# A change to a kernel

A Trainium2 kernel in raw Bass. Each change is traced through the code before it is run; then its result is given, and at the end why.

## The inputs

From the reference program:

~~~python
kernel_name = 'mk_prb_d1_jaxref_r4_c44b06'
~~~

The reference program's inputs, by name, type and shape:

~~~text
L0_attn_x: float32 [2, 2048, 256]
L0_attn_W_Q: float32 [16, 64, 256]
L0_attn_b_Q: float32 [16, 64]
L0_attn_W_K: float32 [16, 64, 256]
L0_attn_b_K: float32 [16, 64]
L0_attn_W_V: float32 [16, 64, 256]
L0_attn_b_V: float32 [16, 64]
L0_attn_W_O: float32 [16, 256, 64]
L0_attn_b_O: float32 [256]
L0_ffn_router_weight: float32 [32, 256]
L0_ffn_e_score_correction_bias: float32 [32]
L0_ffn_gate_up_proj: float32 [32, 256, 256]
L0_ffn_down_proj: float32 [32, 256, 128]
L0_ffn_shared_gate: float32 [512, 256]
L0_ffn_shared_up: float32 [512, 256]
L0_ffn_shared_down: float32 [256, 512]
~~~

## The kernel

This version passes the check below. Parts that the changes do not touch are left out, as marked.

~~~python
from contextlib import ExitStack
import concourse.bass as bass
from concourse import mybir
F32 = mybir.dt.float32
F32R = mybir.dt.float32r
BF16 = mybir.dt.bfloat16
U32 = mybir.dt.uint32
ALU = mybir.AluOpType
ACT = mybir.ActivationFunctionType
AX = mybir.AxisListType
P = 128
B, T, D = 2, 2048, 256
# ... lines 13 to 15 left out
H, DH = 16, 64
E, K = 32, 8
I, SI = 128, 512
CAP = 512
LIMIT, SCALE, EPS = 7.0, 2.5, 1e-5
CH = 512
# ... lines 22 to 24 left out
SLOTS = E * CAP
def wait_pos(eng, sem, value):
    if not isinstance(value, int) or value > 0:
        eng.wait_ge(sem, value)
def wait_apart(eng, sem, value, passed):
    if isinstance(value, int):
        wait_pos(eng, sem, value)
    else:
        eng.wait_ge(sem, value)
        eng.sem_inc(passed, 1)
class Memory:
    def __init__(self, nc, stack, tag):
        self.nc, self.stack, self.tag = nc, stack, tag
    def sb(self, name, shape, dt=F32):
        return self.stack.enter_context(self.nc.sbuf_tensor(f"{self.tag}_{name}", shape, dt))
    def ps(self, name, shape, dt=F32):
        return self.stack.enter_context(self.nc.psum_tensor(f"{self.tag}_{name}", shape, dt))
    def sem(self, name):
        return self.stack.enter_context(self.nc.semaphore(f"{self.tag}_{name}"))
    def sems(self, name, n):
        return [self.sem(f"{name}{i}") for i in range(n)]
def project_and_route(nc, io, scr, keep, ahead):
    with ExitStack() as stack:
        m = Memory(nc, stack, "pr")
        ps = m.ps("ps", [P, 8, CH])
# ... lines 50 to 79 left out
        earlier = m.sb("earlier", [P, P], BF16)
# ... lines 81 to 130 left out
        sp_waits, pool_waits = m.sem("sp_waits"), m.sem("pool_waits")
        block = stack.enter_context(nc.Block())
        XG = NT // 4
# ... lines 134 to 142 left out
        def _(sp):
# ... lines 144 to 162 left out
            sp.dma_start(scr["ye"][SLOTS:SLOTS + P, :], zeros[:, 0:D]).then_inc(zero_stored, 16)
            def store_qk(c):
                for n, u, is_key, pair in qk_units(c):
                    dst = scr["k"].rearrange("(x a) t -> a x t", a=2) if is_key else scr["q"]
                    wait_apart(sp, qk_lo, n + 1, sp_waits)
# ... lines 168 to 176 left out
            with sp.Fori(0, NC) as c:
                wait_apart(sp, base_done, c + 1, sp_waits)
                sp.dma_start(scr["base"][:, bass.ds(c * TPC, TPC), :], base[:, :, :]).then_inc(base_stored, 16)
            with sp.Fori(ROUTED, NC) as c:
                store_qk(c)
            for t in range(NT):
                for half in range(2):
                    n = 2 * t + half
                    wait_apart(sp, v_summed, n + 1, sp_waits)
# ... lines 186 to 188 left out
            for q in range(2):
                sp.wait_ge(scattered[q], NT // 2 * K * 16)
            for e in range(2):
                load_expert(sp, io, scr, ahead, e, e)
            for n in range(4):
                sp.wait_ge(qk_stored[n], NC * H // 4 * 32)
# ... lines 195 to 199 left out
        def _(pool):
            ident = keep["ident"]
# ... lines 202 to 212 left out
            for g in range(4):
                tiles = slice(g * XG, (g + 1) * XG)
                wait_apart(pool, moments_done, g + 1, pool_waits)
                nc.gpsimd.tensor_scalar(veps[:, tiles], moments[:, tiles, 1], EPS, None, ALU.add
                                        ).then_inc(pool_step, 1)
                wait_apart(pool, pool_step, g + 2, pool_waits)
# ... lines 219 to 227 left out
            def scatter(i):
                for q in range(2):
                    wait_apart(pool, scattered[q], i * (K * 16), pool_waits)
                    nc.gpsimd.tensor_copy(stage_i[:, q, :], keep["index"][:, bass.ds(2 * i + q, 1), :]
                                          .rearrange("p a k -> p (a k)"))
                    nc.gpsimd.tensor_copy(stage_x[:, q, :], xn[:, bass.ds(2 * i + q, 1), :]
                                          .rearrange("p a d -> p (a d)")).then_inc(staged, 1)
                    wait_apart(pool, staged, 2 * i + q + 1, pool_waits)
                    for k in range(K):
                        nc.gpsimd.indirect_dma_start(
                            out=scr["xbuf"][:, :],
                            out_offset=bass.IndirectOffsetOnAxis(ap=stage_i[:, q, k:k + 1], axis=0),
                            in_=stage_x[:, q, :], in_offset=None,
                            bounds_check=SLOTS - 1, oob_is_err=False).then_inc(scattered[q], 16)
# ... lines 242 to 244 left out
            for q in range(2):
                pool.wait_ge(scattered[q], NT // 2 * K * 16)
        @block.scalar
        def _(act):
# ... lines 249 to 253 left out
            for c in range(NC):
                for n in (2 * c, 2 * c + 1):
                    act.wait_ge(xt_ready, n + 1)
                    nc.scalar.copy(xnT[:, n % 2, c * CH:(c + 1) * CH], ps[:, n % 4, :]).then_inc(xnT_done, 1)
# ... lines 258 to 260 left out
            for half in range(2):
                act.wait_ge(scores_turned, (half + 1) * NC // 2)
                nc.scalar.copy(score[:, half * 16:half * 16 + 16, :],
                               ps[:, 4 + half, :].rearrange("p (t e) -> p t e", e=E)).then_inc(score_done, 1)
# ... lines 265 to 285 left out
        def _(dve):
            nc.vector.memset(zeros, 0.0).then_inc(zero_made, 1)
            for g in range(4):
                tiles = range(g * XG, (g + 1) * XG)
# ... lines 290 to 352 left out
            rows = ta[:, 0:K, :].rearrange("p k e -> p (k e)")
            flat = top[:, :, :].rearrange("p t k -> p (t k)")
            link(nc.vector.tensor_scalar(rows, flat, 0.0, float(SLOTS + 1), ALU.is_equal, ALU.mult))
            nc.vector.scalar_tensor_tensor(out=keep["index"][:, :, :].rearrange("p t k -> p (t k)"), in0=rows,
                                           scalar=-1.0, in1=flat, op0=ALU.add, op1=ALU.add
                                           ).then_inc(index_done, 1)
# ... lines 359 to 363 left out
                nc.vector.tensor_reduce(keep["gain"][:, :, k:k + 1], tb[:, :, :], AX.X, ALU.add)
            def shared(c):
                for u in range(4):
# ... lines 367 to 369 left out
                    nc.vector.tensor_tensor(hid[:, u, :], silu_g[:, u % 2, :], ps[:, 2 * (u % 2) + 1, :],
                                            ALU.mult).then_inc(hid_done, 1)
# ... lines 372 to 381 left out
            dve.wait_ge(qk_lo, ROUTED * H)
# ... lines 383 to 389 left out
            for u in range(4):
                dve.wait_ge(qk_stored[u], NC * H // 4 * 32)
            for n in range(2 * NT):
                dve.wait_ge(v_ready, n + 1)
                wait_pos(dve, v_stored[n % 4], (n // 4) * 16)
                nc.vector.tensor_tensor(v_rows[:, n % 4, :], ps[:, n % 4, :],
                                        bv[:, (n % 2) * 512:(n % 2 + 1) * 512], ALU.add).then_inc(v_summed, 1)
        @block.tensor
        def _(pe):
# ... lines 399 to 431 left out
            def counts():
                pe.wait_ge(mask_done, 1)
                for h in range(2):
                    nc.tensor.matmul(ps[:, h, :], earlier[:, :], maskb[:, h * 512:(h + 1) * 512],
                                     start=True, stop=True)
                    last = nc.tensor.matmul(ps[:, 2 + h, :], onesb[:, :], maskb[:, h * 512:(h + 1) * 512],
# ... lines 438 to 441 left out
            def qk(c):
                for n, u, is_key, pair in qk_units(c):
                    w = wk if is_key else wq
                    wait_pos(pe, qk_lo, n - 3)
                    for k in range(DK):
                        last = nc.tensor.matmul(ps[:, 4 + u % 4, :], w[:, k, pair * P:(pair + 1) * P],
                                                xnT[:, k, bass.ds(c * CH, CH)],
                                                start=(k == 0), stop=(k == DK - 1))
                    last.then_inc(qk_ready, 1)
                    if isinstance(c, int) and n == COUNTS_AT:
                        counts()
            def gate_up(c, u):
                wait_pos(pe, hid_done, c * 4 + u - 1)
                for bank, w in ((2 * (u % 2), wg), (2 * (u % 2) + 1, wu)):
                    for k in range(DK):
                        last = nc.tensor.matmul(ps[:, bank, :], w[:, k, u * P:(u + 1) * P],
                                                xnT[:, k, bass.ds(c * CH, CH)],
                                                start=(k == 0), stop=(k == DK - 1))
                last.then_inc(gu_ready, 1)
            def shared(c, following):
                for u in range(1, 4):
                    gate_up(c, u)
                if following:
# ... lines 465 to 467 left out
                for j in range(TPC):
                    for u in range(4):
                        last = nc.tensor.matmul(ps[:, 4 + j // 2, (j % 2) * D:(j % 2 + 1) * D],
# ... lines 471 to 477 left out
            pe.wait_ge(qk_lo, ROUTED * H)
            shared(0, True)
            with pe.Fori(1, NC - 1) as c:
# ... lines 481 to 483 left out
            with pe.Fori(ROUTED, NC) as c:
                qk(c)
            for n in range(2 * NT):
                t, half = n // 2, n % 2
                wait_pos(pe, v_summed, n - 3)
                for k in range(DK):
                    last = nc.tensor.matmul(ps[:, n % 4, :], xnT[:, k, t * P:(t + 1) * P],
                                            wv[:, k, half * 512:(half + 1) * 512],
                                            start=(k == 0), stop=(k == DK - 1))
                last.then_inc(v_ready, 1)
def load_expert(sp, io, scr, ahead, e, q):
    sp.dma_start(ahead["xe"][:, q, :, :], scr["xbuf"][bass.ds(e * CAP, CAP), :]
                 .rearrange("(t p) d -> p t d", p=P)).then_inc(ahead["loaded"][q], 16)
    sp.dma_start(ahead["gu"][:, q, :, :], io["gu"][bass.ds(e, 1), :, :, :]
                 .rearrange("a p k o -> p (a k) o")).then_inc(ahead["loaded"][q], 16)
    sp.dma_start(ahead["dn"][:, q, :], io["dn"][bass.ds(e, 1), :, :]
                 .rearrange("a p d -> p (a d)")).then_inc(ahead["loaded"][q], 16)
def run_experts(nc, io, scr, keep, ahead, start):
    with ExitStack() as stack:
        m = Memory(nc, stack, "ex")
        ps = m.ps("ps", [P, 8, CH])
        CT = CAP // P
        xe, gu, dn, loaded = (ahead[name] for name in ("xe", "gu", "dn", "loaded"))
# ... lines 507 to 509 left out
        silu_g = m.sb("silu_g", [P, 2, CAP])
        hid = m.sb("hid", [P, 2, CAP])
        dn_old = m.sb("dn_old", [P, 2, D])
        ye = m.sb("ye", [P, 2, CT, D])
        turned = m.sem("turned")
        xeT_done = m.sem("xeT_done")
        gu_ready = m.sem("gu_ready")
        gate_done = m.sem("gate_done")
        up_done = m.sem("up_done")
        silu_done = m.sem("silu_done")
        hid_done = m.sem("hid_done")
        dn_kept = m.sem("dn_kept")
        down_ready = m.sem("down_ready")
        ye_done = m.sem("ye_done")
        stored = m.sems("stored", 2)
        sp_waits, pool_waits = m.sem("sp_waits"), m.sem("pool_waits")
        block = stack.enter_context(nc.Block())
        @block.sync
        def _(sp):
            def load(i):
                for q in range(2):
                    e = 2 * i + q
                    wait_apart(sp, turned, 2 * i + q - 1, sp_waits)
# ... lines 533 to 539 stand in the diff
        @block.gpsimd
        def _(pool):
            def store(i):
                for q in range(2):
                    e = 2 * i + q
                    wait_apart(pool, ye_done, 2 * i + q + 1, pool_waits)
                    pool.dma_start(scr["ye"][bass.ds(e * CAP, CAP), :].rearrange("(t p) d -> p t d", p=P),
                                   ye[:, q, :, :]).then_inc(stored[q], 16)
            with pool.Fori(0, E // 2) as i:
                store(i)
            for q in range(2):
                pool.wait_ge(stored[q], E // 2 * 16)
        @block.scalar
        def _(act):
            def turn(i, q):
                n = 2 * i + q
                act.wait_ge(turned, n + 1)
                nc.scalar.copy(xeT[:, q, :, :], ps[:, 0:2, :]).then_inc(xeT_done, 1)
            def down(i, q):
                n = 2 * i + q
                act.wait_ge(down_ready, n + 1)
                wait_pos(act, stored[q], i * 16)
                nc.scalar.copy(ye[:, q, :, :].rearrange("p t d -> p (t d)"),
                               ps[:, 2:4, :].rearrange("p b c -> p (b c)")).then_inc(ye_done, 1)
# ... lines 564 to 567 left out
            for q in range(2):
                turn(0, q)
                silu(0, q)
            def both(i):
                for q in range(2):
                    turn(i, q)
# ... lines 574 to 576 left out
            with act.Fori(2, E // 2) as i:
# ... lines 578 to 581 left out
        def _(dve):
            def hidden(i):
                for q in range(2):
# ... lines 585 to 588 left out
                    nc.vector.tensor_scalar(gate[:, q, :], ps[:, 4 + 2 * q, :], LIMIT, None, ALU.min
                                            ).then_inc(gate_done, 1)
                    nc.vector.tensor_scalar(up[:, q, :], ps[:, 5 + 2 * q, :], LIMIT, -LIMIT, ALU.min, ALU.max
# ... lines 592 to 594 left out
                    nc.vector.tensor_tensor(hid[:, q, :], silu_g[:, q, :], up[:, q, :], ALU.mult
                                            ).then_inc(hid_done, 1)
            hidden(0)
            with dve.Fori(1, E // 2) as i:
                hidden(i)
        @block.tensor
        def _(pe):
            def turn(i, q):
                pe.wait_ge(loaded[q], i * 48 + 48)
                wait_pos(pe, xeT_done, 2 * i + q)
                for k in range(DK):
                    for t in range(CT):
                        last = nc.tensor.transpose(ps[:, k, t * P:(t + 1) * P],
                                                   xe[:, q, t, k * P:(k + 1) * P], keep["ident"][:, :])
                last.then_inc(turned, 1)
            def gate_up(i, q):
# ... lines 611 to 613 left out
                for side in range(2):
                    for k in range(DK):
                        last = nc.tensor.matmul(ps[:, 4 + 2 * q + side, :], gu[:, q, k, side * I:(side + 1) * I],
                                                xeT[:, q, k, :], start=(k == 0), stop=(k == DK - 1))
                last.then_inc(gu_ready, 1)
            def down(i, q):
                n = 2 * i + q
                pe.wait_ge(hid_done, n + 1)
                pe.wait_ge(dn_kept, n + 1)
                wait_pos(pe, ye_done, n)
                for t in range(CT):
                    last = nc.tensor.matmul(ps[:, 2 + t // 2, (t % 2) * D:(t % 2 + 1) * D],
                                            hid[:, q, t * P:(t + 1) * P], dn_old[:, q, :], start=True, stop=True)
                last.then_inc(down_ready, 1)
            for q in range(2):
                turn(0, q)
                gate_up(0, q)
            def both(i):
                for q in range(2):
                    turn(i, q)
                    down(i - 1, q)
                    gate_up(i, q)
            both(1)
            with pe.Fori(2, E // 2) as i:
                both(i)
            for q in range(2):
                down(E // 2 - 1, q)
GT = 4
# ... lines 642 to 666 stand in the diff
        m = Memory(nc, stack, "at")
        ps = m.ps("ps", [P, 8, CH])
        q_hh, q_ll, k_hl, q_loaded, k_loaded = (start[name] for name in ("q_hh", "q_ll", "k_hl",
# ... lines 670 to 676 stand in the diff
        turned_sb = m.sb("turned_sb", [P, 2, TURNED, QD, GT, 32])
        acc = m.sb("acc", [P, TILES, D])
        half_max = m.sb("half_max", [P, 2, 2])
        neg_max = m.sb("neg_max", [P, 2])
        half_sum = m.sb("half_sum", [P, TILES, 2])
        total = m.sb("total", [P, TILES])
        inv = m.sb("inv", [P, TILES])
        g_index = m.sb("g_index", [P, K], U32)
# ... lines 685 to 691 stand in the diff
        late_scored = m.sem("late_scored")
        max_step = m.sem("max_step")
        max_done = m.sem("max_done")
        early_exp = m.sem("early_exp")
        late_exp = m.sem("late_exp")
        blocks_done = m.sem("blocks_done")
        exchanged = m.sems("exchanged", 2)
        diag_done = m.sem("diag_done")
        turned = m.sem("turned")
        copied = m.sem("copied")
        pv_done = m.sem("pv_done")
        oT_done = m.sem("oT_done")
        sum_step = m.sem("sum_step")
        inv_done = m.sem("inv_done")
        projected = m.sem("projected")
        scaled = m.sem("scaled")
        added = m.sem("added")
        base_loaded = m.sems("base_loaded", 4)
        first_stored = m.sems("first_stored", 4)
        out_stored = m.sem("out_stored")
        g_staged = m.sem("g_staged")
        gathered = m.sems("gathered", 2)
        g_scaled = m.sem("g_scaled")
        g_added = m.sem("g_added")
# ... lines 716 to 722 stand in the diff
                back = [(s - 1) // GT, (s - PV_LAG) // GT, (s - OUT_LAG) // GT]
# ... lines 724 to 756 stand in the diff
        def _(sp):
            def next_q(b, h, g):
# ... lines 759 to 768 stand in the diff
                sp.dma_start(v[:, first:end, :],
# ... lines 770 to 776 stand in the diff
                group = (b * H + h) * GROUPS + g
                wait_apart(sp, pv_done, GT * (group - 1), sp_waits)
# ... lines 779 to 819 stand in the diff
        @block.gpsimd
        def _(pool):
            def row(k):
                return rows_first[:, k, :] if k < K // 2 else rows_last[:, k - K // 2, :]
            def load_base(b, t):
# ... lines 825 to 910 stand in the diff
                    banks, done = LATE, late_scored
                for u, bank in enumerate(range(*banks)):
                    c = 2 * half + u
                    for q, first in ((q_hh, True), (q_ll, False)):
                        last = nc.tensor.matmul(ps[:, bank, :], q[:, g % 2, j * P:(j + 1) * P],
                                                k_hl[:, side, c * CH:(c + 1) * CH],
# ... lines 917 to 986 stand in the diff
                nc.scalar.activation(prob[:, i % 2, half * 1024:(half + 1) * 1024],
                                     ps[:, banks[0]:banks[1], :].rearrange("p b c -> p (b c)"),
# ... lines 989 to 1024 stand in the diff
            def maximum(s, half):
                i, tile = s["s"], s["tile"]
                dve.wait_ge(late_scored if half else early_scored, tile + 1)
                banks = LATE if half else EARLY[i % 2]
                nc.vector.tensor_reduce(half_max[:, i % 2, half:half + 1], ps[:, banks[0]:banks[1], :],
                                        AX.XY, ALU.max).then_inc(max_step, 1)
                if half == 1:
                    dve.wait_ge(max_step, 2 * tile + 2)
                    wait_pos(dve, early_exp, tile - 1)
                    nc.vector.tensor_scalar(neg_max[:, i % 2:i % 2 + 1], half_max[:, i % 2, 0:1],
                                            half_max[:, i % 2, 1:2], -(DH ** -0.5), ALU.max, ALU.mult
                                            ).then_inc(max_done, 1)
            def turn_blocks(s):
                group, parity, j = s["turn"]
                g = (s["s"] - 1) // GT % GROUPS
                back = 1 if s["s"] == 0 else 0
                dve.wait_ge(early_exp, s["tile"])
                if j == 0:
                    wait_pos(dve, exchanged[parity], exchanges(s["head"] - back, g) - QD * (QD - 1) * 16)
                    wait_pos(dve, diag_done, QD * (group - 1))
                nc.vector.transpose(blocks[:, parity, :, j, :, :].rearrange("p c t k -> p t c k"),
                                    prob[:, (s["s"] - 1) % 2, 0:MOVED * P].rearrange("p (t c k) -> p t c k", c=QD, k=32)
                                    ).then_inc(blocks_done, 1)
            def body(b, h, s):
                if s["scores"]:
                    maximum(s, 0)
                    maximum(s, 1)
                if s["turn"]:
                    turn_blocks(s)
                if s["pv"] and s["pv"][2] == 0:
                    group, g, _ = s["pv"]
                    tiles = slice(g * GT, (g + 1) * GT)
                    dve.wait_ge(early_exp, GT * (group + 1))
                    nc.vector.tensor_tensor(total[:, tiles], half_sum[:, tiles, 0], half_sum[:, tiles, 1], ALU.add
                                            ).then_inc(sum_step, 1)
                    dve.wait_ge(sum_step, group + 1)
                    nc.vector.reciprocal(inv[:, tiles], total[:, tiles]).then_inc(inv_done, 1)
            over_heads(dve, body)
def build(nc, io):
    scr = {
        "xbuf": nc.dram_tensor("xbuf", (SLOTS, D), F32, kind="Internal").ap(),
        "ye": nc.dram_tensor("ye", (SLOTS + P, D), F32, kind="Internal").ap(),
        "q": nc.dram_tensor("q_parts", (2, H * DH, TOK), F32, kind="Internal").ap(),
        "k": nc.dram_tensor("k_parts", (H * P, TOK), F32, kind="Internal").ap(),
        "v": nc.dram_tensor("v_rows", (H, P, NT, DH), F32, kind="Internal").ap(),
        "base": nc.dram_tensor("base", (P, NT, D), F32, kind="Internal").ap(),
    }
    with ExitStack() as stack:
        m = Memory(nc, stack, "keep")
        keep = {
            "ident": m.sb("ident", [P, P]),
            "index": m.sb("index", [P, NT, K], U32),
            "gain": m.sb("gain", [P, NT, K]),
        }
        with ExitStack() as across:
            n = Memory(nc, across, "ahead")
            ahead = {
                "xe": n.sb("xe", [P, 2, CAP // P, D]),
                "gu": n.sb("gu", [P, 2, DK, 2 * I]),
                "dn": n.sb("dn", [P, 2, D]),
                "loaded": n.sems("loaded", 2),
            }
            project_and_route(nc, io, scr, keep, ahead)
            start = {
                "q_hh": n.sb("q_hh", [P, 2, CH], F32R),
                "q_ll": n.sb("q_ll", [P, 2, CH], F32R),
                "k_hl": n.sb("k_hl", [P, 2, T], F32R),
                "q_loaded": n.sems("q_loaded", 2),
                "k_loaded": n.sems("k_loaded", 2),
            }
            run_experts(nc, io, scr, keep, ahead, start)
            attend(nc, io, scr, keep, ahead, start)
def kernel(**inputs):
# ... lines 1098 to 1101 left out
    def halves(w):
        return w.T.reshape(DK, P, -1).transpose(1, 0, 2)
    wo = a["L0_attn_W_O"].transpose(0, 2, 1)
    gu = a["L0_ffn_gate_up_proj"].transpose(0, 2, 1).reshape(E, DK, P, 2 * I)
    laid = {
        "x": a["L0_attn_x"].reshape(TOK, D),
        "wq": halves(a["L0_attn_W_Q"].reshape(H * DH, D)),
        "wk": halves(a["L0_attn_W_K"].reshape(H * DH, D)),
        "wv": halves(a["L0_attn_W_V"].reshape(H * DH, D)),
        "bq": a["L0_attn_b_Q"].reshape(H // 2, P).T,
        "bk": a["L0_attn_b_K"].reshape(H // 2, P).T,
        "bv": a["L0_attn_b_V"].reshape(H * DH),
        "bo": a["L0_attn_b_O"],
        "wo": np.concatenate([wo, wo], axis=1),
# ... lines 1116 to 1133 left out
~~~

## The check

Each version is built for the chip and then run in the instruction-level simulator with its race detector on. The run must end, and the outputs must be finite and agree with the reference within bounds. A version can fail by a data race, a semaphore race, a deadlock, NaN or inf, wrong values, a read of memory that it has not written, or a refusal by the build. The simulator fills memory that was never written with NaN and refuses most reads of bytes that still belong to an earlier tile.

## Change 1, to the kernel above

~~~diff
--- before.py
+++ after.py
@@ -533,7 +533,8 @@
                     wait_apart(sp, gu_ready, 2 * i + q - 1, sp_waits)
                     wait_apart(sp, dn_kept, 2 * i + q - 1, sp_waits)
                     load_expert(sp, io, scr, ahead, e, q)
-            load_k(sp, scr, start, 0, 0, 0)
+            for part in range(2):
+                load_k(sp, scr, start, 0, 0, 0, part)
             load_q(sp, scr, start, 0, 0, 0)
             with sp.Fori(1, E // 2) as i:
                 load(i)
@@ -642,25 +643,25 @@
 TILES = T // P
 GROUPS = TILES // GT
 QD = P // 32
-MOVED = 13
+MOVED = 12
 TURNED = NS - MOVED
 PV_LAG = 2 * GT
 OUT_LAG = 3 * GT + 1
-LAST = OUT_LAG + TILES - 1
-GQ = GT // 2
-PV_PLACES = ((13, 16), (0, 5), (5, 9), (9, 13))
+LAST = OUT_LAG + TILES
+PV_PLACES = ((12, 16), (0, 4), (4, 8), (8, 12))
 ACROSS = (0, 2, 1, 3)
 EARLY = ((0, 2), (4, 6))
 LATE = (2, 4)
-PV_BANK = 6
-UPPER = ((2, 0), (3, 1), (2, 1), (3, 0), (2, 3), (3, 2))
+PV_BANK, TURN_BANK = 6, 7
 def load_q(sp, scr, start, b, h, g):
     for part, dst in ((0, start["q_hh"]), (1, start["q_ll"])):
         src = scr["q"][part, bass.ds(h * DH, DH), b * T + g * CH:b * T + (g + 1) * CH]
         sp.dma_start(dst[:, g % 2, :].bitcast(F32), src.unsqueeze(1).to_broadcast([DH, 2, CH])
                      ).then_inc(start["q_loaded"][g % 2], 16)
-def load_k(sp, scr, start, b, h, side):
-    sp.dma_start(start["k_hl"][:, side, :].bitcast(F32), scr["k"][bass.ds(h * P, P), b * T:(b + 1) * T]
+def load_k(sp, scr, start, b, h, side, part):
+    keys = slice(part * T // 2, (part + 1) * T // 2)
+    sp.dma_start(start["k_hl"][:, side, keys].bitcast(F32),
+                 scr["k"][bass.ds(h * P, P), b * T + part * T // 2:b * T + (part + 1) * T // 2]
                  ).then_inc(start["k_loaded"][side], 16)
 def attend(nc, io, scr, keep, ahead, start):
     with ExitStack() as stack:
@@ -670,7 +671,7 @@
                                                                          "q_loaded", "k_loaded"))
         v = m.sb("v", [P, NS, DH])
         wo = ahead["dn"]
-        oT = ahead["xe"][:, 0, :, :].rearrange("p t d -> p (t d)").rearrange("p (g c) -> p g c", c=CH)[:, :, 0:GQ * P]
+        oT = ahead["xe"][:, 0, :, :].rearrange("p t d -> p (t d)").rearrange("p (g c) -> p g c", c=CH)
         prob = m.sb("prob", [P, 2, T])
         blocks = m.sb("blocks", [P, 2, QD, GT, MOVED, 32])
         moved = m.sb("moved", [P, 2, QD, GT, MOVED, 32])
@@ -685,7 +686,7 @@
         g_gain = m.sb("g_gain", [P, K])
         rows_first = ahead["gu"][:, :, :, :].rearrange("p q k o -> p (q k) o")
         rows_last = ahead["xe"][:, 1, :, :]
-        scaled_sb = m.sb("scaled", [P, GT, D])
+        scaled_sb = m.sb("scaled", [P, 2, D])
         v_loaded = m.sems("v_loaded", GT)
         wo_loaded = m.sems("wo_loaded", 2)
         early_scored = m.sem("early_scored")
@@ -716,7 +717,10 @@
         sp_waits, pool_waits = m.sem("sp_waits"), m.sem("pool_waits")
         block = stack.enter_context(nc.Block())
         def slots(b, h):
+            i, u = h if isinstance(h, tuple) else (0, h)
+            h = 2 * i + u
             head = b * H + h
+            pair, side = b * (H // 2) + i + u // 2, u % 2
             opens = b == 0 and isinstance(h, int) and h == 0
             for s in range(LAST if b == B - 1 and isinstance(h, int) and h == H - 1 else TILES):
                 tile = head * TILES + s
@@ -724,33 +728,27 @@
                 turn = not opens or s >= 1
                 pv = not opens or s >= PV_LAG
                 out = not opens or s >= OUT_LAG
-                place = (s - OUT_LAG) % GT
                 yield dict(
-                    s=s, head=head, tile=tile, scores=s < TILES,
-                    send=(head * GROUPS + (s - 5) // GT, (s - 5) // GT % 2, (s - 5) % GT)
-                    if (not opens or s >= 5) and s < TILES + 5 and (s - 5) % GT < 3 else None,
-                    diag=(head * GROUPS + (s - 6) // GT, (s - 6) // GT % 2, (s - 6) % GT)
-                    if (not opens or s >= 6) and s < TILES + 6 and s % 2 == 0 else None,
+                    s=s, h=h, head=head, tile=tile, scores=s < TILES, side=side, pair=pair,
+                    out_side=1 - side if s < OUT_LAG else side, out_pair=pair - 1 if s < OUT_LAG and not side else pair,
+                    diag=(head * GROUPS + (s - 5) // GT, (s - 5) // GT % 2)
+                    if (not opens or s >= 5) and s < TILES + 5 and (s - 5) % GT == 0 else None,
                     turn=(head * GROUPS + back[0], back[0] % 2, (s - 1) % GT) if turn and s <= TILES else None,
-                    taken=(head * GROUPS + (s - 2) // GT, (s - 2) // GT % 2, (s - 2) % GT)
-                    if s % 2 == 0 and (not opens or s >= 2) and s <= TILES else None, taken_all=head * TILES // 2 + s // 2,
+                    late=(not opens or s >= 2) and s <= TILES + 1,
                     pv=(head * GROUPS + back[1], back[1] % GROUPS, (s - PV_LAG) % GT)
                     if pv and s < PV_LAG + TILES else None,
-                    pv_group=head * GROUPS + back[2] + 1, projected=head * TILES + back[2] * GT + (0, GQ, GQ, GT)[place],
-                    out=[(head * TILES + back[2] * GT + place + half, back[2] % GROUPS, place // 2 + half * GQ, half,
-                          s < OUT_LAG) for half in range(2)]
-                    if out and place % 2 == 0 and s < OUT_LAG + TILES else ())
+                    out=(head * GROUPS + back[2], back[2] % GROUPS, (s - OUT_LAG) % GT, s < OUT_LAG)
+                    if out and s < OUT_LAG + TILES else None)
         def over_heads(eng, body):
             for b in range(B):
                 for s in slots(b, 0):
                     body(b, 0, s)
-                with eng.Fori(1, H - 1) as h:
-                    for s in slots(b, h):
-                        body(b, h, s)
+                with nc.Fori(0, H // 2 - 1, engines=[eng.engine], hint_back_edge=True) as i:
+                    for u in (1, 2):
+                        for s in slots(b, (i, u)):
+                            body(b, (i, u), s)
                 for s in slots(b, H - 1):
                     body(b, H - 1, s)
-        def out_of(s, half):
-            return ps[:, EARLY[(s["s"] + 1) % 2][0] + half, 0:D]
         def exchanges(head, g):
             return (head * (GROUPS // 2) + g // 2 + 1) * (QD * (QD - 1) * 16)
         @block.sync
@@ -759,10 +757,9 @@
                 group = (b * H + h) * GROUPS + g
                 wait_apart(sp, late_scored, GT * (group - 1), sp_waits)
                 load_q(sp, scr, start, b, h, g)
-            def next_k(b, h, side):
-                head = b * H + h
-                wait_apart(sp, late_scored, (head - 1) * TILES + (side + 1) * TILES // 2, sp_waits)
-                load_k(sp, scr, start, b, h, side)
+            def next_k(b, h, side, part):
+                wait_apart(sp, late_scored, (b * H + h - 1) * TILES, sp_waits)
+                load_k(sp, scr, start, b, h, side, part)
             def load_v(b, h, place):
                 wait_apart(sp, pv_done, GT * ((b * H + h) * GROUPS - 1) + place + 1, sp_waits)
                 first, end = PV_PLACES[place]
@@ -770,7 +767,7 @@
                              scr["v"][bass.ds(h, 1), :, b * NS + first:b * NS + end, :]
                              .rearrange("a p t c -> p (a t) c")).then_inc(v_loaded[place], 16)
             def load_wo(b, h, side):
-                wait_apart(sp, projected, (b * H + h) * TILES - TILES // 2 * (1 - side), sp_waits)
+                wait_apart(sp, projected, (b * H + h - 1) * TILES + 1, sp_waits)
                 sp.dma_start(wo[:, side, :], io["wo"][bass.ds(h, 1), :, :].rearrange("a p d -> p (a d)")
                              ).then_inc(wo_loaded[side], 16)
             def exchange(b, h, g):
@@ -779,41 +776,38 @@
                 wait_apart(sp, blocks_done, GT * (group + 1), sp_waits)
                 for turn in range(1, QD):
                     for r, c in zip(ACROSS, ACROSS[turn:] + ACROSS[:turn]):
-                        if r >= QD // 2:
-                            continue
                         sp.dma_start(moved[c * 32:(c + 1) * 32, g % 2, r, :, :, :],
                                      blocks[r * 32:(r + 1) * 32, g % 2, c, :, :, :]
                                      ).then_inc(exchanged[g % 2], 16)
             def store_out(b):
-                for n in range(TILES):
-                    t = n // GT * GT + (0, 2, 1, 3)[n % GT]
-                    sp.wait_ge(added, ((b + 1) * H - 1) * TILES + n + 1)
+                for t in range(TILES):
+                    sp.wait_ge(added, ((b + 1) * H - 1) * TILES + t + 1)
                     sp.dma_start(io["out"][(b * TILES + t) * P:(b * TILES + t + 1) * P, :], acc[:, t, :]
                                  ).then_inc(out_stored, 16)
-            def head_loads(b, h, before, following):
+            def head_loads(b, h, side, before, following):
                 next_q(b, h, 1)
-                next_k(b, h, 1)
                 if before is not None:
                     exchange(*before, GROUPS - 1)
                 next_q(b, h, 2)
                 load_v(b, h, 0)
                 exchange(b, h, 0)
-                load_wo(b, h, 0)
+                load_wo(b, h, side)
                 for place in range(1, GT):
                     load_v(b, h, place)
                 next_q(b, h, 3)
                 if following is not None:
-                    next_k(*following, 0)
+                    next_k(*following, 1 - side, 0)
                 exchange(b, h, 1)
                 if following is not None:
                     next_q(*following, 0)
+                    next_k(*following, 1 - side, 1)
                 exchange(b, h, 2)
-                load_wo(b, h, 1)
             for b in range(B):
-                head_loads(b, 0, (b - 1, H - 1) if b else None, (b, 1))
-                with sp.Fori(1, H - 1) as h:
-                    head_loads(b, h, (b, h - 1), (b, h + 1))
-                head_loads(b, H - 1, (b, H - 2), (b + 1, 0) if b + 1 < B else None)
+                head_loads(b, 0, 0, (b - 1, H - 1) if b else None, (b, 1))
+                with sp.Fori(0, H // 2 - 1) as i:
+                    for u in (1, 2):
+                        head_loads(b, 2 * i + u, u % 2, (b, 2 * i + u - 1), (b, 2 * i + u + 1))
+                head_loads(b, H - 1, 1, (b, H - 2), (b + 1, 0) if b + 1 < B else None)
             exchange(B - 1, H - 1, GROUPS - 1)
             store_out(B - 1)
             sp.wait_ge(out_stored, TILES * 16)
@@ -825,86 +819,79 @@
                 pool.dma_start(acc[:, t, :], scr["base"][:, b * TILES + t, :]).then_inc(base_loaded[t % 4], 16)
             def store_first(t):
                 pool.dma_start(io["out"][t * P:(t + 1) * P, :], acc[:, t, :]).then_inc(first_stored[t % 4], 16)
-            def routed(b, h, s):
-                n = s["head"]
-                if s["s"] % 2:
+            def routed(b, s):
+                k, h, n = s["s"] % K, s["h"], s["head"]
+                part = k // (K // 2)
+                if s["s"] < K:
+                    if k == 0:
+                        tile = b * TILES + h
+                        nc.gpsimd.tensor_copy(g_index[:, :], keep["index"][:, bass.ds(tile, 1), :]
+                                              .rearrange("p a k -> p (a k)"))
+                        nc.gpsimd.tensor_copy(g_gain[:, :], keep["gain"][:, bass.ds(tile, 1), :]
+                                              .rearrange("p a k -> p (a k)")).then_inc(g_staged, 1)
+                        wait_apart(pool, g_staged, n + 1, pool_waits)
+                    nc.gpsimd.indirect_dma_start(
+                        out=row(k), out_offset=None, in_=scr["ye"][:, :],
+                        in_offset=bass.IndirectOffsetOnAxis(ap=g_index[:, k:k + 1], axis=0),
+                        bounds_check=SLOTS, oob_is_err=True).then_inc(gathered[part], 16)
                     return
-                if s["s"] == 0:
-                    tile = b * TILES + h
-                    nc.gpsimd.tensor_copy(g_index[:, :], keep["index"][:, bass.ds(tile, 1), :]
-                                          .rearrange("p a k -> p (a k)"))
-                    nc.gpsimd.tensor_copy(g_gain[:, :], keep["gain"][:, bass.ds(tile, 1), :]
-                                          .rearrange("p a k -> p (a k)")).then_inc(g_staged, 1)
-                    wait_apart(pool, g_staged, n + 1, pool_waits)
+                if k % (K // 2) == 0:
+                    wait_apart(pool, gathered[part], n * 64 + 64, pool_waits)
                 into = acc[:, bass.ds(h, 1), :].rearrange("p a d -> p (a d)")
-                for k in (s["s"] % K, s["s"] % K + 1):
-                    if s["s"] < K:
-                        nc.gpsimd.indirect_dma_start(
-                            out=row(k), out_offset=None, in_=scr["ye"][:, :],
-                            in_offset=bass.IndirectOffsetOnAxis(ap=g_index[:, k:k + 1], axis=0),
-                            bounds_check=SLOTS, oob_is_err=True).then_inc(gathered[k // (K // 2)], 16)
-                    else:
-                        nc.gpsimd.tensor_scalar(row(k), row(k), g_gain[:, k:k + 1], None, ALU.mult
-                                                ).then_inc(g_scaled, 1)
-                        wait_apart(pool, g_scaled, n * K + k + 1, pool_waits)
-                        nc.gpsimd.tensor_tensor(into, into, row(k), ALU.add).then_inc(g_added, 1)
-                        wait_apart(pool, g_added, n * K + k + 1, pool_waits)
-            def diagonal(group, parity, r):
+                nc.gpsimd.tensor_scalar(row(k), row(k), g_gain[:, k:k + 1], None, ALU.mult).then_inc(g_scaled, 1)
+                wait_apart(pool, g_scaled, n * K + k + 1, pool_waits)
+                nc.gpsimd.tensor_tensor(into, into, row(k), ALU.add).then_inc(g_added, 1)
+                wait_apart(pool, g_added, n * K + k + 1, pool_waits)
+            def diagonal(group, parity):
                 wait_apart(pool, blocks_done, GT * (group + 1), pool_waits)
                 wait_apart(pool, pv_done, GT * (group - 1), pool_waits)
-                for q in (r, r + 1):
-                    nc.gpsimd.tensor_copy(moved[q * 32:(q + 1) * 32, parity, q, :, :, :],
-                                          blocks[q * 32:(q + 1) * 32, parity, q, :, :, :]).then_inc(diag_done, 1)
-                    wait_apart(pool, diag_done, QD * group + q + 1, pool_waits)
+                for r in range(QD):
+                    nc.gpsimd.tensor_copy(moved[r * 32:(r + 1) * 32, parity, r, :, :, :],
+                                          blocks[r * 32:(r + 1) * 32, parity, r, :, :, :]).then_inc(diag_done, 1)
             def body(b, h, s):
                 i = s["s"]
-                first, last = isinstance(h, int) and h == 0, isinstance(h, int) and h == H - 1
-                if i % 2 == 0 and 0 < i <= K:
-                    part = (i - 1) // (K // 2)
-                    wait_apart(pool, gathered[part], s["head"] * 64 + 16 * (i - part * (K // 2)), pool_waits)
                 if s["diag"]:
                     diagonal(*s["diag"])
-                if i == 0 and not first and not last:
+                if i == 0 and isinstance(h, tuple) and h[1] == 1:
                     for q in range(4):
                         pool.wait_ge(base_loaded[q], 64 * (b + 1))
-                if b == 1 and first and i % GT == 1:
-                    g = i // GT
-                    for t in range(g * GT, (g + 1) * GT):
+                if s["out"]:
+                    group, g, j, behind = s["out"]
+                    n, t = group * GT + j, g * GT + j
+                    if h == 0 and not behind:
+                        pool.wait_ge(base_loaded[t % 4], 64 * b + 16 * (t // 4 + 1))
+                    wait_apart(pool, scaled, n + 1, pool_waits)
+                    nc.gpsimd.tensor_tensor(acc[:, t, :], acc[:, t, :], scaled_sb[:, t % 2, :], ALU.add
+                                            ).then_inc(added, 1)
+                    wait_apart(pool, added, n + 1, pool_waits)
+                    if b == 0 and h == H - 1 and not behind or b == 1 and h == 0 and behind:
+                        store_first(t)
+                        if t >= 2:
+                            pool.wait_ge(first_stored[(t - 2) % 4], 16 * ((t - 2) // 4 + 1))
+                            load_base(1, t - 2)
+                if b == 1 and h == 0 and i == OUT_LAG:
+                    for t in range(TILES - 2, TILES):
                         pool.wait_ge(first_stored[t % 4], 16 * (t // 4 + 1))
                         load_base(1, t)
-                for n, g, j, half, behind in s["out"]:
-                    t = g * GT + j
-                    if first and not behind:
-                        pool.wait_ge(base_loaded[t % 4], 64 * b + 16 * (t // 4 + 1))
-                    wait_apart(pool, scaled, n + 1, pool_waits)
-                    nc.gpsimd.tensor_tensor(acc[:, t, :], acc[:, t, :], scaled_sb[:, j, :], ALU.add
-                                            ).then_inc(added, 1)
-                    wait_apart(pool, added, n + 1, pool_waits)
-                    if b == 0 and last and not behind or b == 1 and first and behind:
-                        store_first(t)
-                if b == 0 and first and i < TILES // 2:
+                if b == 0 and h == 0 and i < TILES // 2:
                     for t in (2 * i, 2 * i + 1):
                         load_base(0, t)
-                if first and i == K:
+                if h == 0 and i == K:
                     pool.wait_ge(base_loaded[0], 64 * b + 16)
                 if i < TILES:
-                    routed(b, h, s)
+                    routed(b, s)
             over_heads(pool, body)
         @block.tensor
         def _(pe):
             def score(s, half):
                 i, head, tile = s["s"], s["head"], s["tile"]
-                g, j, side = i // GT, i % GT, i // (TILES // 2)
+                g, j, side = i // GT, i % GT, s["side"]
                 if half == 0:
                     if j == 0:
                         pe.wait_ge(q_loaded[g % 2], 32 * (head * 2 + g // 2) + 32)
-                    if i % (TILES // 2) == 0:
-                        pe.wait_ge(k_loaded[side], 16 * head + 16)
+                    if i == 0:
+                        pe.wait_ge(k_loaded[side], 32 * s["pair"] + 32)
                     wait_pos(pe, early_exp, tile - 1)
-                    if i % 2:
-                        wait_pos(pe, copied, s["taken_all"])
-                    else:
-                        wait_pos(pe, scaled, s["projected"])
                     banks, done = EARLY[i % 2], early_scored
                 else:
                     wait_pos(pe, late_exp, tile)
@@ -917,70 +904,73 @@
                                                 start=first, stop=not first)
                 last.then_inc(done, 1)
             def transpose(s):
-                pe.wait_ge(late_exp, s["tile"])
-                pe.wait_ge(early_exp, s["tile"])
-                for a in range(2):
-                    for j in range(TURNED):
-                        t = MOVED + j
-                        last = nc.tensor.transpose(ps[:, EARLY[1][0] + a, j * P:(j + 1) * P],
-                                                   prob[:, a, t * P:(t + 1) * P], keep["ident"][:, :])
+                tile = s["tile"] - 2
+                pe.wait_ge(late_exp, tile + 1)
+                wait_pos(pe, copied, tile)
+                if s["out"]:
+                    wait_pos(pe, scaled, s["out"][0] * GT + s["out"][2])
+                for j in range(TURNED):
+                    t = MOVED + j
+                    last = nc.tensor.transpose(ps[:, TURN_BANK, j * P:(j + 1) * P],
+                                               prob[:, s["s"] % 2, t * P:(t + 1) * P], keep["ident"][:, :])
                 last.then_inc(turned, 1)
             def times_v(s):
                 group, g, place = s["pv"]
                 parity = g % 2
                 tiles = range(*PV_PLACES[place])
                 if place == 0:
-                    pe.wait_ge(copied, GT // 2 * (group + 1))
+                    pe.wait_ge(copied, GT * (group + 1))
                     wait_pos(pe, oT_done, group)
                 else:
                     pe.wait_ge(diag_done, QD * (group + 1))
                     pe.wait_ge(exchanged[parity], exchanges(s["head"] - (1 if s["s"] < PV_LAG else 0), g))
                 pe.wait_ge(v_loaded[place], 16 * (s["head"] + (1 if s["s"] >= PV_LAG else 0)))
                 for t in tiles:
-                    for half in range(2):
-                        side, queries = half * DH, slice(half * GQ, (half + 1) * GQ)
-                        p_T = (moved[:, parity, :, queries, t, :] if t < MOVED else
-                               turned_sb[:, parity, t - MOVED, :, queries, :])
-                        last = nc.tensor.matmul(ps[side:side + DH, PV_BANK, 0:GQ * P], v[:, t, :], p_T,
-                                                start=(place == 0 and t == tiles[0]),
-                                                stop=(place == GT - 1 and t == tiles[-1]))
+                    side = t % 2 * DH
+                    p_T = moved[:, parity, :, :, t, :] if t < MOVED else turned_sb[:, parity, t - MOVED, :, :, :]
+                    last = nc.tensor.matmul(ps[side:side + DH, PV_BANK, :], v[:, t, :], p_T,
+                                            start=(place == 0 and t < tiles[0] + 2),
+                                            stop=(place == GT - 1 and t >= tiles[-1] - 1))
                 last.then_inc(pv_done, 1)
             def project(s):
-                for n, g, j, half, behind in s["out"]:
-                    if j == 0:
-                        pe.wait_ge(oT_done, s["pv_group"])
-                        pe.wait_ge(wo_loaded[g // 2], 16 * (s["head"] + (0 if behind else 1)))
-                    if half == 0:
-                        pe.wait_ge(early_exp, min(s["s"], TILES) + s["head"] * TILES)
-                        wait_pos(pe, scaled, n)
-                    rows, queries = slice(half * DH, (half + 1) * DH), slice(j % GQ * P, (j % GQ + 1) * P)
-                    nc.tensor.matmul(out_of(s, half), oT[rows, g % 2, queries], wo[rows, g // 2, :],
-                                     start=True, stop=True).then_inc(projected, 1)
+                group, g, j, behind = s["out"]
+                n = group * GT + j
+                if j == 0:
+                    pe.wait_ge(oT_done, group + 1)
+                    pe.wait_ge(wo_loaded[s["out_side"]], 16 * s["out_pair"] + 16)
+                wait_pos(pe, scaled, n)
+                if s["late"]:
+                    pe.wait_ge(copied, s["tile"] - 1)
+                for side in (0, DH):
+                    last = nc.tensor.matmul(ps[side:side + DH, TURN_BANK, 0:D],
+                                            oT[:, g % 2, j * P + side:j * P + side + DH], wo[:, s["out_side"], :],
+                                            start=True, stop=True)
+                last.then_inc(projected, 1)
             def body(b, h, s):
+                if s["late"]:
+                    transpose(s)
                 if s["scores"]:
                     score(s, 0)
                     score(s, 1)
-                project(s)
-                if s["taken"]:
-                    transpose(s)
+                if s["out"]:
+                    project(s)
                 if s["pv"]:
                     times_v(s)
             over_heads(pe, body)
         @block.scalar
         def _(act):
             def take(s):
-                group, parity, j = s["taken"]
-                act.wait_ge(turned, s["taken_all"])
+                group, parity, j = s["turn"]
+                act.wait_ge(turned, s["tile"])
                 wait_pos(act, pv_done, GT * (group - 2) + 1)
-                nc.scalar.copy(turned_sb[:, parity, :, :, j:j + 2, :].rearrange("p t r a c -> p (t r) a c"),
-                               ps[:, EARLY[1][0]:EARLY[1][1], 0:TURNED * P].rearrange("p a (t c) -> p t a c", c=32)
-                               ).then_inc(copied, 1)
+                nc.scalar.copy(turned_sb[:, parity, :, :, j, :],
+                               ps[:, TURN_BANK, 0:TURNED * P].rearrange("p (t r c) -> p t r c", r=QD, c=32)).then_inc(copied, 1)
             def exponent(s, half):
                 i, tile = s["s"], s["tile"]
                 wait_pos(act, blocks_done, tile - 1)
                 if half == 1:
                     act.wait_ge(max_done, tile + 1)
-                    wait_pos(act, turned, s["taken_all"])
+                    wait_pos(act, turned, tile - 1)
                     banks, done = LATE, late_exp
                 else:
                     banks, done = EARLY[i % 2], early_exp
@@ -989,36 +979,30 @@
                                      ACT.Exp, bias=neg_max[:, i % 2:i % 2 + 1], scale=DH ** -0.5,
                                      accum_out=half_sum[:, i % TILES, half:half + 1]).then_inc(done, 1)
             def scale_out(s):
-                for n, g, j, half, _ in s["out"]:
-                    act.wait_ge(projected, n + 1)
-                    if j == 0:
-                        act.wait_ge(inv_done, s["pv_group"])
-                    wait_pos(act, added, n - GT + 1)
-                    t = g * GT + j
-                    nc.scalar.activation(scaled_sb[:, j, :], out_of(s, half), ACT.Identity, scale=inv[:, t:t + 1]
-                                         ).then_inc(scaled, 1)
-            def send_upper(group, parity, part):
-                act.wait_ge(blocks_done, GT * (group + 1))
-                wait_pos(act, pv_done, GT * (group - 1))
-                for r, c in UPPER[2 * part:2 * part + 2]:
-                    nc.scalar.dma_start(moved[c * 32:(c + 1) * 32, parity, r, :, :, :],
-                                        blocks[r * 32:(r + 1) * 32, parity, c, :, :, :]).then_inc(exchanged[parity], 16)
+                group, g, j, _ = s["out"]
+                n, t = group * GT + j, g * GT + j
+                act.wait_ge(projected, n + 1)
+                if j == 0:
+                    act.wait_ge(inv_done, group + 1)
+                wait_pos(act, added, n - 1)
+                nc.scalar.activation(scaled_sb[:, t % 2, :], ps[:, TURN_BANK, 0:D], ACT.Identity,
+                                     scale=inv[:, t:t + 1]).then_inc(scaled, 1)
             def body(b, h, s):
-                scale_out(s)
-                if s["taken"]:
+                if s["out"]:
+                    scale_out(s)
+                if s["scores"]:
+                    exponent(s, 1)
+                if s["turn"]:
                     take(s)
                 if s["scores"]:
-                    exponent(s, 1)
                     exponent(s, 0)
                 if s["pv"] and s["pv"][2] == GT - 1:
                     group, g, _ = s["pv"]
                     act.wait_ge(pv_done, GT * (group + 1))
                     wait_pos(act, projected, GT * (group - 1))
                     nc.scalar.copy(oT[:, g % 2, :].rearrange("p (j r c) -> p r j c", r=QD, c=32),
-                                   ps[:, PV_BANK, 0:GQ * P].rearrange("p (r j c) -> p r j c", j=GQ, c=32)
+                                   ps[:, PV_BANK, :].rearrange("p (r j c) -> p r j c", j=GT, c=32)
                                    ).then_inc(oT_done, 1)
-                if s["send"]:
-                    send_upper(*s["send"])
             over_heads(act, body)
         @block.vector
         def _(dve):
~~~

### Trace

1. Hunks in order.
- `run_experts` sync: two half loads of K for head 0, side 0.
- Constants: `MOVED` 13 to 12, so `TURNED` is 4; `LAST` is 29; new `PV_PLACES`; bank 7 becomes `TURN_BANK`. `load_k` takes `part`.
- `oT` widens to two slots of 512; `scaled_sb` shrinks to two slots.
- `slots`: heads as `(i, u)`, K/wo `side` and `pair`, new `diag`, `late` and `out`. `over_heads` runs two heads per trip.
- Sync: `next_k`, `load_wo`, all 12 exchange DMAs, `store_out` order, `head_loads`.
- Pool: `routed`, `diagonal`, the `out` add, storing and reloading of `acc`.
- PE: `score` waits, `transpose` and `project` in bank 7, `times_v` into two half-partition groups.
- Scalar: `take`, `exponent`, `scale_out`, `oT` copy; `send_upper` is gone.

2. Space. `blocks` and `moved` each lose 2·4·4·32·4 = 4096 bytes per partition, `turned_sb` gains 4096 and `scaled_sb` loses 2048. The total falls. `oT` views 1024 floats of `xe[:, 0]`; `rows_last` is `xe[:, 1]`, so they stay disjoint.

3. Head numbering. The loop gives i = 0..6 and u = 1, 2: heads 1..14, with 0 and 15 outside. Head 1 has side 1, pair 0; head 2 side 0, pair 1; head 14 side 0, pair 7; head 15 side 1, pair 15//2 = 7. For slots below 13 the previous head projects: side 0 gives pair-1 and side 1, side 1 gives the same pair and side 0. Both name the right `wo` copy.

4. K. Is side 0 overwritten while read? `next_k` for head n waits `late_scored` at (n-1)·16, so head n-2, the last user of that side, is fully scored. Two parts add 32 per head, and PE waits `32 * s["pair"] + 32`, the whole sum. Head 0 gets its 32 in `run_experts`. Head 1's waits are 0 and are skipped on a fresh side.

5. `wo`. Head n waits `projected` at (n-1)·16+1: head n-2's 16 projections and one of n-1. The earlier reader and its wait on `wo_loaded` are thus past. PE asks 16·pair+16. Closed for the first heads (negative value) and for later heads.

6. Bank 7. PE slot s transposes tile s-2 there, then projects there. Can the projection destroy columns not yet taken? `pe.wait_ge(copied, s["tile"] - 1)` demands tile s-2's copy. Can transposes destroy an unscaled projection? `wait_pos(pe, scaled, s["out"][0] * GT + s["out"][2])` demands every earlier scale. Slots without `out` but with `late` are head 0's slots 2..12, before any projection. After slot 17 of the last head no transpose remains. The PSUM collision rule is met in both directions.

7. Does that alternation deadlock? Scalar slot s runs `scale_out(s)`, late exp, `take(s)`, early exp. `take(s)` waits `turned` ≥ tile, reached by PE slot s+1's first work. That work needs `late_exp` ≥ tile (scalar slot s-1), `copied` ≥ tile-1 (take of s-1) and `scaled` through slot s (already done in scalar slot s). PE slot s itself needs `late_exp` from s-1 and `early_exp` from s-2. In slot 20 counted over the heads (head 1, slot 4), the take of tile 19 waits for PE slot 21, whose conditions are all earlier. At slot 16 of the final head the take waits for the slot 17 transposes, present because `late` runs to `TILES + 1`. No cycle.

8. `prob` reuse. Late exp of tile s overwrites tile s-2: it waits `blocks_done` ≥ tile-1 and `turned` ≥ tile-1, both meaning tile s-2 read. The transposes read columns 1536..2047, all late half, under `late_exp`. The vector transpose reads 0..1535 under `early_exp`; scalar issues the late half of the same tile ahead of it on its strict FIFO queue.

9. `times_v`. Place 0 covers t = 12..15; starts at 12 (partitions 0-63) and 13 (64-127). Place 3 covers 8..11, stops at 10 and 11. Do the two open groups clear each other? The Trainium skill's PSUM page says groups in different quadrants of one bank are independent; these occupy separate quadrant pairs. Even and odd key sums land in the two halves, and K = 128 projection against `np.concatenate([wo, wo], axis=1)` adds them. Values agree.

10. Query order. `moved[:, parity, :, :, t, :]` and `turned_sb` both give (r, j, c), 4·4·32 = 512. The copy reads "(r j c)" and writes "(j r c)". `project` takes 64 queries at j·128+side into PSUM partitions side..side+63, so row order matches `acc`. `turned_sb` is rewritten after `GT * (group - 2) + 1`, the last place that reads it.

11. Exchange. Three turns of four give 12 DMAs, 192 per group, matching `QD * (QD - 1) * 16`. With scalar's sends removed, all counts come from sync. `pv_done` GT·(group-1) protects `moved`; `blocks_done` supplies the data. `diagonal` adds 4 per group, matching `QD`. Dropping its inner waits exposes nothing: the four copies write disjoint partitions, and consumers wait for all four.

12. Sync order. In head h, exchange of group 3 of h-1 needs h slot 0's vector work; q1 is issued before it. `load_v` place 0 needs slot 4, which q1 serves; places 1..3 need slots 5..7, which the already issued exchange serves. q3 needs slot 7, exchange 1 slot 8, next q0 slot 11, exchange 2 slot 12. Slot 9 needs exchange 0 and V place 1, both issued before. No item waits on a slot that needs a later item.

13. Pool routing. Slots 0..7 gather; slots 8 and 12 wait the full 64 of each part before scaling. Does removing the paced waits free a row too early? The next head's gather follows the `g_added` waits of all eight rows, and `g_index` is rewritten after both gather sums. Closed.

14. `acc` between batches. Last head of b = 0, slots 13..15, finishes t = 0..2; the next head's slots 0..12 finish 3..15. Each stores t, then waits store t-2 and reloads it; 14 and 15 reload at slot 13. Tile 0 reloads before routing at slot 8, which waits 64+16. Are increments of reloads 0 and 4 able to mix on `base_loaded[0]`? Reload 4 waits for store 4, issued behind reload 0 on the Pool queue, but in batch 0 four loads on one semaphore are in flight there. The DMA page warns that a shared count does not identify one transfer, so this stays a residual risk; the printed code does not decide how the detector treats it.

15. `scaled_sb` slot t%2 waits `added` ≥ n-1, so n-2 is consumed. `oT` slot g%2 waits `projected` GT·(group-1), group-2 finished. PV bank restarts after `oT_done` ≥ group.

16. `nc.Fori(..., engines=[eng.engine], hint_back_edge=True)` is a new builder form whose signature is not printed; no fault follows from it.

17. Forecast: no certain fault. The riskiest new access is bank 7 shared by transposes and projection, closed by the `copied` and `scaled` waits. The residual doubts are the shared base-load count and the loop form. A pass is expected.

Verdict before the run: it passes the check (chance of passing: 83 in 100).

### Result

The version failed with a data race.

~~~text
RaceCondition: Serialization hazard (Pool instruction with Q7 core 2 reading SBUF partitions 32-47 then Pool instruction with Q7 core 0 reading SBUF partitions 32-47): the earlier instruction completes at semaphore $205 >= 64 and engine Pool has only waited for $205 >= 0 when the current instruction issues; two Q7 cores both reading, or both writing, the same 16 SBUF partitions at the same time can corrupt data and hang the Pool engine (seen on trn2 hardware). Make the Pool engine wait for the earlier instruction's completion before it issues the current one.
Earlier instruction:
I-4159 :  PL DMACopy out=[dt.float32@ahead_gu_set+768:[[1024, 128], [1, 256]]] in=[dt.float32@ye_set:[[256, 16512], [1, 256]], dt.uint32@at_g_index_set+3:[[8, 128], [1, 1]], R[Pool_val_16384_4157]] queue=qPoolDynamic mode=Copy oob_is_err=True cce_op=AluOpType.bypass single_packet=False ant_dge_precooked=False  update:S[at_gathered0]+=16
Current instruction:
I-4167 :  PL TensorCopy out=[dt.float32@at_moved_set+394752:[[12288, 32], [1, 1536]]] in=[dt.float32@at_blocks_set+394752:[[12288, 32], [1, 1536]]]  update:S[at_diag_done]++1
~~~

## Trying a fix

The message pairs an indirect gather with a diagonal copy. The gather reads `g_index` element 3, so it is k = 3, whose end brings `gathered[0]` to 64. The copy starts at 394752 = 32·12288 + 1536: partition 32, r = 1, parity 0. Its core 0 reads partitions 32-47, where the gather used core 2. In head 0, slots 0 to 4 issue gathers 0 to 4 and slot 5 runs `diagonal`. The change removed the paced `gathered[part]` wait ahead of it, so Pool had waited for 0. Step 13 looked only at reuse of the rows and of `g_index`. Step 11's dropped `diag_done` wait is the same slip in the other direction: full-width Pool work follows unfinished offset copies. A repair can have all issued gathers complete before `diagonal`, and its copies complete after.

~~~diff
--- before.py
+++ after.py
@@ -849,7 +849,11 @@
                     nc.gpsimd.tensor_copy(moved[r * 32:(r + 1) * 32, parity, r, :, :, :],
                                           blocks[r * 32:(r + 1) * 32, parity, r, :, :, :]).then_inc(diag_done, 1)
+                wait_apart(pool, diag_done, QD * (group + 1), pool_waits)
             def body(b, h, s):
                 i = s["s"]
                 if s["diag"]:
+                    for part in range(2):
+                        sent = min(max(i - part * (K // 2), 0), K // 2)
+                        wait_apart(pool, gathered[part], s["head"] * 64 + 16 * sent, pool_waits)
                     diagonal(*s["diag"])
                 if i == 0 and isinstance(h, tuple) and h[1] == 1:
~~~

Diagonals run at slots 1, 5, 9, 13 and 17. The waits count one gather at slot 1, four and one at slot 5, and all eight from slot 9, exactly what has been issued. Later gathers follow the waits on Pool, so the counts are safe. The four copies touch disjoint partitions and need one wait after them. No gather depends on later Pool work, so no cycle arises. The remaining risk is a later fault hidden by this early stop, such as the reload of `acc`. Chance of passing: 82 in 100.

The patched version passed the check.

The run confirms that ordering around `diagonal` clears the reported hazard; the patched version was not run on a chip. The patch cures the fault: Pool waits for real completions. It gives up overlap between the diagonals and the newest gather; a wait after the `r` = 0 copy would also do. No run tested the `diag_done` hunk alone. "Diagonals run at slots 1, 5, 9, 13 and 17" is too broad: 17 occurs only in the final head, and the opening head has no slot 1.

## Why change 1 failed

Cores are counted from the operand's start, so the `r` = 0 copy keeps the gather's core map. Before the change, the paced gather waits and the `diag_done` wait after each copy supplied that order. The message describes corruption and a Pool hang seen on trn2, so a chip run could come out wrong or hang.

The trace in hindsight. Step 13 went wrong. It asked only "Does removing the paced waits free a row too early?" and tested row reuse. The removed `if i % 2 == 0 and 0 < i <= K:` block stood before `diagonal`: in slot 4 it waited for all of part 0, in slot 6 for two gathers of part 1. That protected the slot 6 copies. The printed `diag` arithmetic, now slot 5, showed them preceding the first gather wait in slot 8.

Step 11 was also false in "Dropping its inner waits exposes nothing". The copies are disjoint among themselves, but slot 5's next gather starts at partition 0 while the copies at 32, 64 and 96 may be running. That second exposure was not run separately; the patched version has a wait for it.

Step 14's doubt about `base_loaded` was not what the run reported. Those lines remain in the patched version, whose simulator pass does not settle the chip.

In step 5, "(negative value)" fits head 0 alone: head 1 waits for a `projected` count of 1, which head 0's first projection supplies, so that step's conclusion stands.

To carry over. Copies on disjoint partitions, such as the four of one `diagonal`, need no such wait among themselves.
